# A change to a kernel

A Trainium2 kernel in raw Bass. Each change is traced through the code before it is run; then its result is given, and at the end why.

## The inputs

From the reference program:

~~~python
kernel_name = 'mk_gnn_preln_d4_gnn_r32_5a6da7'
~~~

The reference program's inputs, by name, type and shape:

~~~text
x: float32 [50000, 128]
src: int32 [25000]
dst: int32 [25000]
edge_attr_4: float32 [25000, 4]
L0_gnn_a_i: float32 [128]
L0_gnn_a_j: float32 [128]
L0_gnn_W: float32 [128, 128]
L1_gnn_agg_W: float32 [128, 128]
L1_gnn_agg_b: float32 [128]
L1_gnn_edge_W1: float32 [4, 128]
L1_gnn_edge_b1: float32 [128]
L1_gnn_edge_W2: float32 [128, 1]
L1_gnn_edge_b2: float32 [1]
L1_gnn_upd_W1: float32 [256, 128]
L1_gnn_upd_b1: float32 [128]
L1_gnn_upd_W2: float32 [128, 128]
L1_gnn_upd_b2: float32 [128]
L1_gnn_ln_g: float32 [128]
L1_gnn_ln_b: float32 [128]
L1_gnn_res_W: float32 [128, 128]
L2_gnn_W: float32 [128, 128]
L3_gnn_eps: float32 [1]
L3_gnn_W1: float32 [128, 256]
L3_gnn_b1: float32 [256]
L3_gnn_W2: float32 [256, 128]
L3_gnn_b2: float32 [128]
~~~

## The kernel

This version passes the check below. Parts that the changes do not touch are left out, as marked.

~~~python
from contextlib import ExitStack, contextmanager
import concourse.bass as bass
from concourse import mybir
F32 = mybir.dt.float32
BF16 = mybir.dt.bfloat16
I32 = mybir.dt.int32
ALU = mybir.AluOpType
ACT = mybir.ActivationFunctionType
N = 50000
E = 25000
D = 128
P = 125
ET = E // P
K = 4
EG = ET // K
NG = N // (P * K)
# ... lines 17 to 19 left out
W = 3
# ... lines 21 to 25 left out
class Steps:
    def __init__(self, eng, sem, base, passed, between=()):
        self.eng, self.sem, self.value, self.passed, self.between = eng, sem, base, passed, list(between)
    def __call__(self, ins):
        ins.then_inc(self.sem, 1)
        self.value = self.value + 1
        if self.between:
            self.between.pop(0)()
        self.eng.wait_ge(self.sem, self.value)
    def rest(self):
        for emit in self.between:
            emit()
# ... lines 38 to 47 left out
def roots(dve, step, s, last, lo, hi):
    step(last)
    dve.sem_inc(step.passed, 1)
    for k in range(lo, hi):
        last = dve.bn_aggr(s.mv[:, k, :], s.st[:, k, :])
    step(last)
    v, a, y = (x[:, lo:hi] for x in (s.v, s.a, s.y))
    step(dve.tensor_scalar(v, s.mv[:, lo:hi, 1], EPS, None, ALU.add))
    step(dve.tensor_scalar(a.bitcast(I32), v.bitcast(I32), 1, None, ALU.logical_shift_right))
    step(dve.tensor_scalar(y.bitcast(I32), a.bitcast(I32), -1.0, float(MAGIC), ALU.mult, ALU.add))
    for n in range(3):
        step(dve.scalar_tensor_tensor(a, y, -0.5, y, ALU.mult, ALU.mult))
        step(dve.tensor_tensor(a, a, v, ALU.mult))
        last = dve.scalar_tensor_tensor(y, a, 1.5, y, ALU.add, ALU.mult)
        if n < 2:
            step(last)
    return last
def minus_mean_over_root(dve, s, lo, hi):
    return dve.scalar_tensor_tensor(s.nmr[:, lo:hi], s.mv[:, lo:hi, 0], -1.0, s.y[:, lo:hi], ALU.mult, ALU.mult)
# ... lines 67 to 75 left out
def wait(eng, s, value):
    if not isinstance(value, int) or value > 0:
        eng.wait_ge(s, value)
def there(g, n):
    return not isinstance(g, int) or 0 <= g < n
def program(nc, stop, a, out):
    with ExitStack() as whole:
        bank = [whole.enter_context(nc.psum_tensor(f"bank{i}", [128, 512], F32)) for i in range(8)]
# ... lines 84 to 130 left out
        with semaphores(nc, whole, last=True) as sem:
# ... lines 132 to 137 left out
def semaphores(nc, whole, last=False):
    with ExitStack() as ctx:
# ... lines 140 to 148 left out
        with nc.Block() as block:
            def clear(eng, part):
                for s in list(known.values())[part::5]:
# ... lines 152 to 174 left out
def prepare(nc, a, sem, sb, bank, ident, dst_t, src_t, key_t, prev_t, end_t, add_t, row_t):
    with ExitStack() as ctx:
        loaded, made, step_s = sem("p_loaded"), sem("p_made"), sem("p_step")
# ... lines 178 to 180 left out
        spares = -(-ET // (W * K))
        spare = sb("spare", [P, spares * W * K], F32, ctx)
        isend = sb("isend", [P, ET], F32, ctx)
        tmp = sb("tmp", [P, ET], F32, ctx)
        with nc.Block() as block:
            @block.sync
            def _(sp):
                sp.dma_start(dst_t[:, :], a["dst_t"]).then_inc(loaded, 16)
                sp.dma_start(src_t[:, :], a["src_t"]).then_inc(loaded, 16)
                sp.dma_start(nxt_i[0:P - 1, :], a["dst_t"][1:P, :]).then_inc(loaded, 16)
                sp.dma_start(nxt_i[P - 1:P, 0:ET - 1], a["dst_t"][0:1, 1:ET]).then_inc(loaded, 16)
                sp.dma_start(nxt_i[P - 1:P, ET - 1:ET], a["dst_t"][P - 1:P, ET - 1:ET]).then_inc(loaded, 16)
                sp.dma_start(prev_i[:, 1:ET], a["dst_t"][P - 1:P, 0:ET - 1].broadcast_to([P, ET - 1])).then_inc(loaded, 16)
            @block.gpsimd
            def _(pool):
                pool.memset(ident[:, :], 0.0).then_inc(made, 1)
                pool.wait_ge(made, 1)
                pool.affine_select(out=ident[:, :], in_=ident[:, :], compare_op=ALU.not_equal, fill=1.0,
                                   base=0, pattern=[[-1, 128]], channel_multiplier=1).then_inc(made, 1)
                pool.iota(row_t[:, :], pattern=[[GC, EG], [1, K]], base=0, channel_multiplier=K)
                pool.iota(spare[:, :], pattern=[[0, spares], [P, W * K]], base=N,
                          channel_multiplier=1, allow_small_or_imprecise_dtypes=True).then_inc(made, 1)
            @block.vector
            def _(dve):
                step = Steps(dve, step_s, 0, None)
                dve.wait_ge(loaded, 96)
# ... lines 207 to 210 left out
                dve.wait_ge(made, 3)
                step(dve.tensor_scalar(tmp[:, :], prev_t[:, :], 1.0, ident[0:P, P - 1:P], ALU.add, ALU.mult))
# ... lines 213 to 215 left out
                step(dve.scalar_tensor_tensor(tmp[:, :], key_t[:, :], float(SKIP), isend[:, :], ALU.subtract, ALU.mult))
                step(dve.tensor_scalar(end_t[:, :], tmp[:, :], float(SKIP), None, ALU.add))
                step(dve.tensor_tensor(tmp[:, :], key_t[:, :], spare[:, 0:ET], ALU.subtract))
                step(dve.tensor_tensor(nxt[:, :], tmp[:, :], isend[:, :], ALU.mult))
                step(dve.tensor_tensor(add_t[:, :], nxt[:, :], spare[:, 0:ET], ALU.add))
def edge_rows(nc, a, sem, sb, bank, agg0, agg1, x3, means3, ends, h_dst, si, sj, src_p, dst_p, ew_t):
    with ExitStack() as ctx:
# ... lines 223 to 225 left out
        R = 4
# ... lines 227 to 229 left out
        ln = [Stats(t_, f"ln{b}", 2 * K) for b in range(2)]
# ... lines 231 to 237 left out
        b2 = t_("b2", [P, 1])
# ... lines 239 to 243 left out
        staged, stats, relued, dots, copied, step_s, hid_mm, hid_done, ew_mm = (
            sem("a_" + s) for s in ("staged", "stats", "relued", "dots", "copied", "step", "hid_mm", "hid_done", "ew_mm"))
# ... lines 246 to 248 left out
        with nc.Block() as block:
            @block.sync
            def _(sp):
# ... lines 252 to 259 left out
                sp.dma_start(b2[:, :], row("L1_gnn_edge_b2").broadcast_to([P, 1])).then_inc(consts, 16)
# ... lines 261 to 265 left out
                def supply(j, b, i):
                    wait(sp, hid_mm, j - 1)
# ... lines 268 to 273 left out
            def _(pool):
# ... lines 275 to 277 left out
                def gather(j, b, i):
                    wait(pool, relued, 2 * K * (j - R + 1))
# ... lines 280 to 290 left out
            def _(dve):
                dve.wait_ge(consts, 128)
                def dot(j, c):
                    def one(k, o, h, v):
                        ins = dve.scalar_tensor_tensor(junk[:, o + k, :], h, 1.0, v[:, :], ALU.mult, ALU.mult,
                                                       accum_out=sc[c][:, o + k:o + k + 1])
                        if o and k == K - 1:
                            ins.then_inc(dots, 1)
                    return ([lambda k=k: one(k, 0, h_dst[:, ds((j * K + k) * D, D)], ai) for k in range(K)]
                            + [lambda k=k: one(k, K, hs[c][:, k, :], aj) for k in range(K)])
                def scores(j, b, i, between=()):
                    c = b % 2
                    step = Steps(dve, step_s, j * STATS, passed, between)
                    dve.wait_ge(gathered[b], 128 * (i + 1))
                    for k in range(2 * K):
                        last = moments(dve, ln[c], k, xg[b][:, k, :])
                    step(roots(dve, step, ln[c], last, 0, 2 * K))
                    minus_mean_over_root(dve, ln[c], 0, 2 * K).then_inc(stats, 1)
                    step.rest()
                def group(j, b, i):
                    c = b % 2
                    dve.wait_ge(relued, 2 * K * (j + 1))
                    wait(dve, copied, j - 1)
                    if there(j + 2, EG):
                        scores(j + 2, (b + 2) % R, i + (b + 2) // R, dot(j, c))
                    else:
                        for emit in dot(j, c):
                            emit()
# ... lines 319 to 325 left out
            def _(act):
                act.wait_ge(consts, 128)
                def relu(j, b, i):
                    c = b % 2
                    act.wait_ge(stats, j + 1)
                    wait(act, dots, j - 1)
                    for k in range(2 * K):
                        o = h_dst[:, ds((j * K + k) * D, D)] if k < K else hs[c][:, k - K, :]
                        act.activation(o, xg[b][:, k, :], ACT.Relu, bias=ln[c].nmr[:, k:k + 1],
                                       scale=ln[c].rstd[:, k:k + 1]).then_inc(relued, 1)
# ... lines 336 to 339 left out
                act.activation(ew_t[:, :], bank[2][0:P, 0:ET], ACT.Sigmoid, bias=b2[:, 0:1])
# ... lines 341 to 357 left out
def softmax(nc, sem, sb, bank, ident, si, sj, dst_p, alpha, earlier, spare):
    with ExitStack() as ctx:
# ... lines 360 to 363 left out
        row = {n: t_("row_" + n, [1, 128]) for n in
               ("k0", "kl", "cont", "on", "g_on", "g_cont", "onb", "g_onb", "g_contb", "edge", "run", "enter", "rev")}
        step_s, rows_s, cols_s, e1, e2, made = (sem("s_" + n) for n in ("step", "rows", "cols", "e1", "e2", "made"))
        counts = {"step": 0, "t": 0}
        jobs = []
        with nc.Block() as block:
            @block.gpsimd
            def _(pool):
                pool.memset(earlier[:, :, :, :], 1.0).then_inc(made, 1)
                pool.wait_ge(made, 1)
# ... lines 374 to 376 left out
                last.then_inc(made, 1)
                pool.iota(spare[:, :], pattern=[[P, K]], base=N, channel_multiplier=1,
                          allow_small_or_imprecise_dtypes=True).then_inc(made, 1)
            @block.vector
            def _(dve):
                step = Steps(dve, step_s, 0, None)
# ... lines 383 to 396 left out
                step(dve.scalar_tensor_tensor(e[:, :], f[:, :], 0.01, f[:, :], ALU.mult, ALU.max))
# ... lines 398 to 400 left out
                step(dve.tensor_scalar(gate[:, :], same[:, :], 1.0, BIG, ALU.subtract, ALU.mult))
# ... lines 402 to 408 left out
                step(dve.tensor_tensor(r["on"], r["edge"], r["cont"], ALU.mult))
                step(dve.tensor_scalar(r["g_on"], r["on"], 1.0, BIG, ALU.subtract, ALU.mult))
                step(dve.tensor_scalar(r["g_cont"], r["cont"], 1.0, BIG, ALU.subtract, ALU.mult))
                step(dve.memset(r["g_contb"], -BIG))
                step(dve.tensor_copy(row["g_contb"][0:1, 0:P - 1], row["g_cont"][0:1, 1:P]))
                step(dve.tensor_scalar(r["onb"], r["edge"], 1.0, BIG, ALU.subtract, ALU.mult))
                step(dve.tensor_tensor(r["g_onb"], r["g_contb"], r["onb"], ALU.min))
                def back_max(x, res):
                    step(dve.tensor_tensor_scan(f2[:, ::-1], gate_b[:, ::-1], x[:, ::-1], -BIG, ALU.add, ALU.max))
                    to_row(row["edge"], f2[:, 0:1])
                    step(dve.tensor_tensor_scan(row["run"][0:1, P - 1::-1], row["g_onb"][0:1, P - 1::-1],
                                                row["edge"][0:1, P - 1::-1], -BIG, ALU.add, ALU.max))
                    step(dve.memset(r["enter"], -BIG))
                    step(dve.tensor_tensor(row["enter"][0:1, 0:P - 1], row["run"][0:1, 1:P], row["g_contb"][0:1, 0:P - 1], ALU.add))
                    to_col(row["enter"])
                    step(dve.tensor_tensor_scan(res[:, ::-1], gate_b[:, ::-1], x[:, ::-1], cols[:, 0:1], ALU.add, ALU.max))
                step(dve.tensor_tensor_scan(f[:, :], gate[:, :], e[:, :], -BIG, ALU.add, ALU.max))
                to_row(row["edge"], f[:, ET - 1:ET])
                step(dve.tensor_tensor_scan(r["run"], r["g_on"], r["edge"], -BIG, ALU.add, ALU.max))
                step(dve.memset(r["enter"], -BIG))
                step(dve.tensor_tensor(row["enter"][0:1, 1:P], row["run"][0:1, 0:P - 1], row["g_cont"][0:1, 1:P], ALU.add))
# ... lines 430 to 434 left out
                step(dve.tensor_tensor_scan(f[:, :], same[:, :], w[:, :], 0.0, ALU.mult, ALU.add))
                to_row(row["edge"], f[:, ET - 1:ET])
                step(dve.tensor_tensor_scan(r["run"], r["on"], r["edge"], 0.0, ALU.mult, ALU.add))
                step(dve.memset(r["enter"], 0.0))
                step(dve.tensor_tensor(row["enter"][0:1, 1:P], row["run"][0:1, 0:P - 1], row["cont"][0:1, 1:P], ALU.mult))
                to_col(row["enter"])
                step(dve.tensor_tensor_scan(f[:, :], same[:, :], w[:, :], cols[:, 0:1], ALU.mult, ALU.add))
                back_max(f, bk)
                step(dve.reciprocal(f[:, :], bk[:, :]))
                step(dve.tensor_tensor(alpha[:, :], w[:, :], f[:, :], ALU.mult))
# ... lines 445 to 449 left out
            def _(pe):
                for n, kind in enumerate(jobs):
# ... lines 452 to 456 left out
class Place:
# ... lines 458 to 462 left out
    def set(self, dve, g, b, half, t):
        wait(dve, self.placed[b % 2], 16 * self.n * half)
# ... lines 465 to 476 left out
def scatter_by_source(nc, a, sem, sb, bank, agg0, h_dst, alpha, src_p, earlier, spare, end_t, row_t, ends):
    with ExitStack() as ctx:
# ... lines 479 to 483 left out
        cnt, pick, diff = ([t_(f"{n}{b}", [P, K]) for b in range(2)] for n in ("cnt", "pick", "diff"))
# ... lines 485 to 487 left out
        keys_in = [sem(f"b_keys_in{b}") for b in range(2)]
# ... lines 489 to 493 left out
        with nc.Block() as block:
            @block.sync
            def _(sp):
                def load_keys(j, b, i):
                    wait(sp, msgs, j - 1)
                    sp.dma_start(keyrow[b][:, :], a["src_p"][ds(j * K, K), :].rearrange("(o k) p -> o (k p)", o=1)
                                 .broadcast_to([P, GC])).then_inc(keys_in[b], 16)
                over(sp, EG, 2, 1, load_keys)
            @block.gpsimd
            def _(pool):
                def scatter(j, b, i):
# ... lines 505 to 509 left out
                    wait(pool, added, 64 * j)
# ... lines 511 to 519 left out
            def _(dve):
                dve.tensor_copy(key[:, :], src_p[:, :]).then_inc(first, 1)
                dve.wait_ge(first, 1)
                def group(j, b, i):
                    place.set(dve, j, b, i, j * K)
                    step = Steps(dve, step_s, j * 4, passed)
                    wait(dve, summed, j - 1)
                    dve.wait_ge(keys_in[b], 16 * (i + 1))
                    for k in range(K):
                        t = j * K + k
                        dve.tensor_scalar(msg[b][:, k, :], h_dst[:, ds(t * D, D)], alpha[:, ds(t, 1)], None, ALU.mult)
# ... lines 531 to 533 left out
                    for k in range(K):
                        last = dve.scalar_tensor_tensor(junk[:, k, :], same[b][:, k, :], 1.0,
                                                        earlier[:, k, :, :].rearrange("p j q -> p (j q)"),
                                                        ALU.mult, ALU.mult, accum_out=cnt[b][:, k:k + 1])
                    step(last)
                    dve.tensor_scalar(pick[b][:, :], cnt[b][:, :], 0.5, None, ALU.is_lt)
                    step(dve.tensor_tensor(diff[b][:, :], key[:, ds(j * K, K)], spare[:, :], ALU.subtract))
                    step(dve.tensor_tensor(cnt[b][:, :], diff[b][:, :], pick[b][:, :], ALU.mult))
                    wait(dve, added, 64 * (j - 1))
                    dve.tensor_tensor(idx[b][:, :], cnt[b][:, :], spare[:, :], ALU.add).then_inc(indices, 1)
                over(dve, EG, 2, 1, group)
            @block.scalar
            def _(act):
                def sums_out(j, b, i):
                    act.wait_ge(summed, j + 1)
                    wait(act, added, 64 * (j - 1))
# ... lines 550 to 552 left out
            def _(pe):
                def sums(j, b, i):
                    pe.wait_ge(msgs, j + 1)
                    wait(pe, totals, j - 1)
# ... lines 557 to 562 left out
def layer0_nodes(nc, a, sem, sb, bank, ident, agg0, x1, node_rows, end_t, row_t, ends):
    with ExitStack() as ctx:
        t_ = lambda name, shape, dt=F32: sb("c_" + name, shape, dt, ctx)
        R = 6
# ... lines 567 to 574 left out
        loaded = [sem(f"c_loaded{b}") for b in range(R)]
# ... lines 576 to 581 left out
        with nc.Block() as block:
            @block.sync
            def _(sp):
                sp.dma_start(w[:, :], a["L0_gnn_W"]).then_inc(w_in, 16)
                def load(g, b):
                    sp.dma_start(ag[b][:, :, :], node_rows(agg0, g)).then_inc(loaded[b], 16)
                    sp.dma_start(x[b][:, :, :], node_rows(a["x"], g)).then_inc(loaded[b], 16)
# ... lines 589 to 599 left out
            def _(pe):
                def turn(g, b, i):
                    pe.wait_ge(loaded[b], 32 * (i + 1))
# ... lines 603 to 605 left out
                def product(g, b, i):
# ... lines 607 to 609 left out
                    wait(pe, act_done, g - 1)
# ... lines 611 to 618 left out
            def _(dve):
                dve.wait_ge(w_in, 16)
                dve.tensor_tensor(wi[:, :], w[:, :], ident[:, :], ALU.add).then_inc(w_made, 1)
                def evacuate(g, b, i):
                    dve.wait_ge(turned, g + 1)
                    wait(dve, mm, g - 1)
                    dve.tensor_copy(at[b % 2][:, :], bank[b % 2][:, 0:GC]).then_inc(turned_out, 1)
                def add_rows(g, b, i):
                    dve.wait_ge(act_done, g + 1)
                    wait(dve, stored[b], 16 * i)
                    dve.tensor_tensor(flat(z[b]), flat(y[b % 2]), flat(x[b]), ALU.add).then_inc(sums, 1)
                def group(g, b, i):
                    place.set(dve, g, b, R // 2 * i + b // 2, 2 * g + 2 - b % 2)
                    evacuate(g, b, i)
                    if there(g - 1, NG):
                        add_rows(g - 1, (b - 1) % R, i if b else i - 1)
                over(dve, NG, R, 1, group)
                add_rows(NG - 1, (NG - 1) % R, (NG - 1) // R)
            @block.scalar
            def _(act):
                def gelu(g, b, i):
                    act.wait_ge(mm, g + 1)
                    wait(act, sums, g - 1)
                    act.activation(flat(y[b % 2]), bank[2 + b % 2][0:P, 0:K * D], ACT.Gelu).then_inc(act_done, 1)
                over(act, NG, R, 1, gelu)
            @block.gpsimd
            def _(pool):
                over(pool, NG, 2, 1, lambda g, b, i: place.write(pool, g, b, passed))
                place.end(pool, NG)
def edges(nc, a, sem, sb, bank, layer, ident, x, agg, src_t, key_t, prev_t, to_t, ew_t, ends=None, ends_t=None):
    with ExitStack() as ctx:
        nm = f"e{layer}_"
# ... lines 651 to 658 stand in the diff
        to_i = [t_(f"to_i{b}", [P, K], I32) for b in three]
        keyrow = [t_(f"keyrow{b}", [P, GC], I32) for b in two]
        same = [t_(f"same{b}", [P, K, P]) for b in range(B)]
        carry = [t_(f"carry{b}", [P, K, P]) for b in range(B)]
        ln = [Stats(t_, f"ln{b}", 2 * K) for b in three] if layer == 3 else [Stats(t_, f"ln{b}", K) for b in two]
        msg = [t_(f"msg{b}", [P, K, D + 1]) for b in three]
        run = [t_(f"run{b}", [P, K, D + 1]) for b in range(B)]
        cnt = [t_(f"cnt{b}", [P, K]) for b in two]
        res = [t_(f"res{b}", [P, K, D]) for b in three]
        if layer == 1:
            h = [t_(f"h{b}", [P, K, D]) for b in two]
            ht = [t_(f"ht{b}", [D, GC]) for b in two]
            m = [t_(f"m{b}", [P, K, D]) for b in two]
            bias, part = t_("bias", [65, D]), t_("part", [65, D])
            split, ones = t_("split", [65, D], BF16), t_("ones", [65, P], BF16)
        if layer != 3:
            w = t_("w", [D, D])
        if layer == 2:
            rt = [t_(f"rt{b}", [D, GC]) for b in two]
        gathered = [sem(f"{nm}gathered{b}", pool=True) for b in ring]
        keys_in = [sem(f"{nm}keys_in{b}") for b in two]
        written = [sem(f"{nm}written{b}", pool=layer != 3) for b in three]
        passed = sem("passed")
        ready, from_set, to_set, step_s, stats, relued, matrices, run_mm, run_out, results = (
            sem(nm + s) for s in ("ready", "from_set", "to_set", "step", "stats", "relued", "matrices", "run_mm",
                                  "run_out", "results"))
# ... lines 685 to 689 left out
        if layer == 1:
            silued, msgs, made, made_s = (sem(nm + s) for s in ("silued", "msgs", "made", "made_s"))
# ... lines 692 to 694 left out
        with nc.Block() as block:
            @block.sync
            def _(sp):
# ... lines 698 to 702 left out
                def load_keys(j, b, i):
                    wait(sp, matrices, j - 1)
                    sp.dma_start(keyrow[b][:, :], a["dst_rows"][ds(j * K, K), :].rearrange("(o k) p -> o (k p)", o=1)
                                 .broadcast_to([P, GC])).then_inc(keys_in[b], 16)
                def store(j, b):
                    sp.wait_ge(results, j + 1)
                    sp.dma_start(agg[ds(j * GC, GC), :].rearrange("(p k) d -> p k d", k=K), res[b % W][:, :, :]).then_inc(written[b % W], 16)
# ... lines 710 to 713 left out
                if layer == 3:
# ... lines 715 to 719 left out
                    for s in three:
                        sp.wait_ge(written[s], 16 * len(range(s, EG, W)))
# ... lines 722 to 724 left out
            def _(pool):
                def gather(j, b):
                    wait(pool, relued, K * (j - R + 1))
# ... lines 728 to 734 left out
                def write(j, b):
                    pool.wait_ge(to_set, j + 1)
                    pool.sem_inc(passed, 1)
                    pool.wait_ge(results, j + 1)
                    pool.sem_inc(passed, 1)
                    for k in range(K):
                        to = bass.IndirectOffsetOnAxis(ap=to_i[b % W][:, k:k + 1], axis=0)
                        if layer == 2:
                            pool.indirect_dma_start(out=agg[:, :], out_offset=to, in_=res[b % W][:, k, :], in_offset=None,
                                                    compute_op=ALU.add).then_inc(written[b % W], 16)
                        else:
                            pool.indirect_dma_start(out=agg[:, :], out_offset=to, in_=res[b % W][:, k, :], in_offset=None,
                                                    bounds_check=N - 1, oob_is_err=False).then_inc(written[b % W], 16)
# ... lines 748 to 755 left out
                if layer != 3:
                    for j in range(EG - LAG, EG):
                        write(j, j % R)
                    for s in three:
                        pool.wait_ge(written[s], 64 * len(range(s, EG, W)))
            @block.vector
            def _(dve):
                def set_from(j, b):
                    dve.tensor_copy(from_i[b][:, :], src_t[:, ds(j * K, K)]).then_inc(from_set, 1)
                def set_to(j, b, i):
                    wait(dve, written[b % W], 64 * (2 * i + b // W))
                    dve.tensor_copy(to_i[b % W][:, :], to_t[:, ds(j * K, K)]).then_inc(to_set, 1)
                def normalize(j, b, i, between=()):
                    c = b % 2
                    step = Steps(dve, step_s, j * STATS, passed, between)
                    wait(dve, relued, K * (j - 1))
                    dve.wait_ge(gathered[b], 64 * (i + 1))
                    for k in range(K):
                        last = moments(dve, ln[c], k, xg[b][:, k, :])
                    step(roots(dve, step, ln[c], last, 0, K))
                    minus_mean_over_root(dve, ln[c], 0, K).then_inc(stats, 1)
                    step.rest()
                def pair_moments(c, i):
                    dve.wait_ge(gathered[c % R], 64 * (i + c // R + 1))
                    for k in range(K):
                        last = moments(dve, ln[(c + 1) // 2 % W], (0 if c % 2 else K) + k, xg[c % R][:, k, :])
                    return last
                def pair_roots(q, s, last, lo, hi, between):
                    step = Steps(dve, step_s, q * STATS, passed, between)
                    step(roots(dve, step, s, last, lo, hi))
                    minus_mean_over_root(dve, s, lo, hi).then_inc(stats, 1)
                    step.rest()
                def compare(j, b):
                    def one(k, matrix, keys, last):
                        t = j * K + k
                        ins = dve.tensor_scalar(matrix[b % B][:, k, :], keyrow[b % 2][:, k * P:(k + 1) * P], keys[:, ds(t, 1)], None, ALU.is_equal)
                        if last:
                            ins.then_inc(matrices, 1)
                        return ins
                    return [lambda k=k, m=m, y=y: one(k, m, y, k == K - 1 and m is carry)
                            for k in range(K) for m, y in ((same, key_t), (carry, prev_t))]
                def weigh(j, b):
                    dve.wait_ge(silued, j + 1)
# ... lines 799 to 848 stand in the diff
                    set_from(b, b)
                for msg_b in msg:
                    dve.memset(msg_b[:, :, D:D + 1], 1.0)
                for run_b in run:
                    last = dve.memset(run_b[:, :, :], 0.0)
                last.then_inc(ready, 1)
                if layer == 1:
                    dve.wait_ge(consts, n_consts)
                    bias_parts(dve, Steps(dve, made_s, 0, None), made, bias, part, split, ones)
                if layer == 3:
                    pair_roots(0, ln[0], pair_moments(0, 0), K, 2 * K, [])
                    set_from(R, 0)
# ... lines 861 to 868 stand in the diff
                    set_from(R, 0)
                    dve.wait_ge(keys_in[0], 16)
                    normalize(1, 1, 0, compare(0, 0))
                    normalize(2, 2, 0)
                if layer == 1:
# ... lines 874 to 881 stand in the diff
                def relu(j, c, i, k):
                    if layer == 3:
                        s, n, value = ln[(c + 1) // 2 % W], (0 if c % 2 else K) + k, R // 2 * i + (c + 1) // 2 + 1
                    else:
                        s, n, value = ln[c % 2], k, j + 1
                    if k == 0:
                        act.wait_ge(stats, value)
                    act.activation(h[c % 2][:, k, :] if layer == 1 else msg[c % W][:, k, 0:D], xg[c % R][:, k, :], ACT.Relu,
                                   bias=s.nmr[:, n:n + 1], scale=s.rstd[:, n:n + 1]).then_inc(relued, 1)
                def run_copy(j, b, k):
                    if layer == 3 and k == 0:
                        wait(act, results, j - B + 1)
                    act.wait_ge(run_mm, K * j + k + 1)
                    act.activation(run[b % B][:, k, :], run_at(k), ACT.Copy).then_inc(run_out, 1)
                def evacuate(j, b):
                    act.wait_ge(turned, j + 1)
                    if layer == 1:
                        act.activation(ht[b % 2][:, :], bank[b % 2][:, 0:GC], ACT.Copy).then_inc(turned_out, 1)
                    else:
                        act.activation(rt[b % 2][:, :], bank[6][:, 0:GC], ACT.Copy).then_inc(turned_out, 1)
# ... lines 902 to 904 left out
                def products(j, b, i):
                    wait(act, written[b % W], 64 * (2 * i + b // W))
                    act.wait_ge(mm, j + 1)
                    act.activation(flat(res[b % W]), bank[7][0:P, 0:K * D], ACT.Copy).then_inc(results, 1)
                def group(j, b, i):
                    before, b_before, i_before = j - 1, (b - 1) % R, (i if b else i - 1)
                    if layer == 2 and there(before, EG):
                        evacuate(before, b_before)
# ... lines 913 to 920 left out
                    if layer == 2 and there(before, EG):
                        products(before, b_before, i_before)
# ... lines 923 to 934 left out
            def _(pe):
# ... lines 936 to 938 left out
                if layer == 1:
                    pe.wait_ge(made, 1)
# ... lines 941 to 945 left out
                def linear(j, b, k):
                    o = bank[2 + b % 2]
                    if k == 0:
                        put_bias(pe, o, ones, split)
                        pe.wait_ge(turned_out, j + 1)
                    ins = pe.matmul(o[0:P, k * D:(k + 1) * D], ht[b % 2][:, k * P:(k + 1) * P], w[:, :],
                                    start=False, stop=(k == K - 1))
                    if k == K - 1:
                        ins.then_inc(mm, 1)
                def turn_runs(j, b):
                    pe.wait_ge(run_out, K * (j + 1))
                    for k in range(K):
                        last = pe.transpose(bank[6][:, k * P:(k + 1) * P], run[b % B][:, k, 0:D], ident[0:P, 0:P])
                    last.then_inc(turned, 1)
                def times_w(j, b, k):
                    if k == 0:
                        wait(pe, results, j)
                        pe.wait_ge(turned_out, j + 1)
                    ins = pe.matmul(bank[7][0:P, k * D:(k + 1) * D], rt[b % 2][:, k * P:(k + 1) * P], w[:, :],
                                    start=True, stop=True)
                    if k == K - 1:
                        ins.then_inc(mm, 1)
                def group(j, b, i):
# ... lines 969 to 976 left out
                    for k in range(K):
                        pe.matmul(run_at(k), same[b % B][:, k, :], msg[b % W][:, k, :], start=True, stop=False)
# ... lines 979 to 982 left out
                        before = run[b % B][:, k - 1, :] if k else run[(b - 1) % B][:, K - 1, :]
                        wait(pe, run_out, K * j + k)
                        pe.matmul(run_at(k), carry[b % B][:, k, :], before, start=False, stop=True).then_inc(run_mm, 1)
# ... lines 986 to 997 left out
def bias_parts(dve, step, made, row, part, split, ones):
    dve.memset(ones[:, :], 0.0)
    step(dve.memset(split[:, :], 0.0))
    for p in (0, 32, 64):
        dve.memset(ones[p:p + 1, :], 1.0)
    for p in (0, 32, 64):
        step(dve.tensor_copy(split[p:p + 1, :], row[p:p + 1, :]))
    for p in (32, 64):
        step(dve.tensor_tensor(part[p:p + 1, :], row[p:p + 1, :], split[p:p + 1, :], ALU.subtract))
        step(dve.tensor_copy(split[p:p + 1, :], part[p:p + 1, :]))
    step(dve.tensor_tensor(part[64:65, :], part[64:65, :], split[64:65, :], ALU.subtract))
    dve.tensor_copy(split[64:65, :], part[64:65, :]).then_inc(made, 1)
def put_bias(pe, o, ones, split):
    pe.matmul(o[0:P, 0:K * D].rearrange("p (k d) -> p k d", k=K), ones[:, :],
              split[:, :].rearrange("p (o d) -> p o d", o=1).broadcast_to([65, K, D]), start=True, stop=False)
def layer1_nodes(nc, a, sem, sb, bank, ident, x1, agg1, x2, x3, node_rows):
    with ExitStack() as ctx:
        t_ = lambda name, shape, dt=F32: sb("d_" + name, shape, dt, ctx)
        R = 10
# ... lines 1017 to 1020 left out
        b2 = t_("b2", [65, D])
        part = t_("part", [65, D])
        b2s = t_("b2s", [65, D], BF16)
        ones = t_("ones", [65, P], BF16)
# ... lines 1025 to 1031 left out
        early = [Stats(t_, f"early{b}", 2 * K) for b in two]
        ln = [Stats(t_, f"ln{b}", 2 * K) for b in two]
        loaded, stored = ([sem(f"d_{s}{b}") for b in ring] for s in ("loaded", "stored"))
        consts, b2_in, gains_in, made, made_s, first_s, step_s, normed, turned, evac, mm, silued, mo, stats, onormed, sums = (
            sem("d_" + s) for s in ("consts", "b2_in", "gains_in", "made", "made_s", "first_s", "step_s", "normed", "turned", "evac",
                                    "mm", "silued", "mo", "stats", "onormed", "sums"))
        passed = sem("passed")
        flat = lambda ap: ap.rearrange("p k d -> p (k d)")
        with nc.Block() as block:
            @block.sync
            def _(sp):
                def load(g, b):
                    sp.dma_start(x[b][:, :, :], node_rows(x1, g)).then_inc(loaded[b], 16)
                    sp.dma_start(ag[b][:, :, :], node_rows(agg1, g)).then_inc(loaded[b], 16)
# ... lines 1046 to 1054 left out
                sp.dma_start(b2[:, :], row("L1_gnn_upd_b2", 65)).then_inc(b2_in, 16)
# ... lines 1056 to 1071 left out
            def _(dve):
                def x_moments(g, b, s):
                    return [lambda k=k: moments(dve, s, k, x[b][:, k, :]) for k in range(K)]
                def group(g, b, i):
                    c = b % 2
                    lo, between = (0 if there(g + 5, NG) else K), []
                    if there(g + 6, NG):
                        dve.wait_ge(loaded[(b + 6) % R], 32 * (i + (b + 6) // R + 1))
                        between = x_moments(g + 6, (b + 6) % R, ln[1 - c])
                    step = Steps(dve, step_s, g * STATS, passed, between)
                    wait(dve, normed, g + 4 if there(g + 3, NG) else NG)
                    dve.wait_ge(mo, g + 1)
                    for k in range(K):
                        last = moments(dve, ln[c], K + k, bank[6 + c][0:P, k * D:(k + 1) * D])
                    step(roots(dve, step, ln[c], last, lo, 2 * K))
                    minus_mean_over_root(dve, ln[c], lo, 2 * K).then_inc(stats, 1)
                    step.rest()
                for g in range(4):
                    dve.wait_ge(loaded[g], 32)
                for g in range(4):
# ... lines 1092 to 1108 stand in the diff
                def normalize(g, b):
                    s, lo = (early[g // 2], g % 2 * K) if isinstance(g, int) and g < 4 else (ln[1 - b % 2], 0)
                    act.wait_ge(stats, max(g - 1, 1 + g // 2) if isinstance(g, int) else g - 1)
                    wait(act, turned, g - 1)
                    for k in range(K):
                        last = act.activation(h[b % 2][:, k, :], x[b][:, k, :], ACT.Relu,
                                              bias=s.nmr[:, lo + k:lo + k + 1], scale=s.rstd[:, lo + k:lo + k + 1])
                    last.then_inc(normed, 1)
                def evacuate(g, b):
                    c = b % 2
                    act.wait_ge(turned, g + 1)
                    act.activation(ht[b % H][:, :], bank[c][:, 0:GC], ACT.Copy)
                    act.activation(at[c][:, :], bank[2 + c][:, 0:GC], ACT.Copy).then_inc(evac, 1)
                def silu(g, b):
                    c = b % 2
                    act.wait_ge(mm, g + 1)
                    act.activation(ut[c][:, :], bank[4 + c][:, 0:GC], ACT.Silu, bias=b1[:, 0:1]).then_inc(silued, 1)
                def out_normalize(g, b):
                    c = b % 2
                    act.wait_ge(stats, g + 4)
                    wait(act, sums, 3 * (g - 1))
                    for k in range(K):
                        last = act.activation(yn[c][:, k, :], bank[6 + c][0:P, k * D:(k + 1) * D], ACT.Identity,
                                              bias=ln[c].nmr[:, K + k:K + k + 1], scale=ln[c].rstd[:, K + k:K + k + 1])
# ... lines 1133 to 1149 left out
            def _(pool):
                pool.wait_ge(gains_in, 32 * K)
                def finish(g, b, i):
                    c = b % 2
                    pool.wait_ge(onormed, g + 1)
                    pool.tensor_tensor(yn[c][:, :, :], yn[c][:, :, :], gain[:, :, :], ALU.mult).then_inc(sums, 1)
                    wait(pool, stored[b], 32 * i)
# ... lines 1157 to 1161 left out
            def _(pe):
# ... lines 1163 to 1175 left out
                def outer(g, b):
                    c = b % 2
                    o = bank[6 + c]
                    wait(pe, onormed, g - 1)
                    put_bias(pe, o, ones, b2s)
# ... lines 1181 to 1195 left out
                pe.wait_ge(made, 1)
                over(pe, NG, R, 2, group)
                outer(NG - 1, (NG - 1) % R)
def layer3_nodes(nc, a, sem, sb, bank, ident, x3, means3, ends_t, out, node_rows):
    with ExitStack() as ctx:
        t_ = lambda name, shape, dt=F32: sb("f_" + name, shape, dt, ctx)
        R, A = 12, 6
# ... lines 1203 to 1207 left out
        b2 = t_("b2", [65, D])
        part = t_("part", [65, D])
        b2s = t_("b2s", [65, D], BF16)
        ones = t_("ones", [65, P], BF16)
# ... lines 1212 to 1217 left out
        ln = [Stats(t_, f"ln{b}", 2 * K) for b in two]
        loaded = [sem(f"f_loaded{b}") for b in ring]
        stored = [sem(f"f_stored{b}") for b in short]
        gathered = [sem(f"f_gathered{b}", pool=True) for b in short]
        consts, rows_in, indices, made, made_s, step_s, stats, hs, normed, turned, rst, mm, relued2, mo, results, sums = (
            sem("f_" + s) for s in ("consts", "rows_in", "indices", "made", "made_s", "step_s", "stats", "hs", "normed",
                                    "turned", "rst", "mm", "relued2", "mo", "results", "sums"))
# ... lines 1225 to 1227 left out
        with nc.Block() as block:
            @block.sync
            def _(sp):
                def load(g, c):
                    sp.dma_start(x[c][:, :, :], node_rows(x3, g)).then_inc(loaded[c], 16)
# ... lines 1233 to 1240 left out
                sp.dma_start(b2[:, :], a["L3_gnn_b2"].rearrange("(o d) -> o d", o=1).broadcast_to([65, D])).then_inc(rows_in, 16)
# ... lines 1242 to 1251 left out
            def _(pool):
                def gather(g, b):
                    wait(pool, normed, g - A + 1)
# ... lines 1255 to 1268 left out
            def _(dve):
                def pair_moments(q, c):
                    return [lambda n=n: moments(dve, ln[c // 2 % 2], n, x[(c + n // K) % R][:, n % K, :])
                            for n in range(2 * K)]
                def wait_loaded(c, i):
                    for n in two:
                        dve.wait_ge(loaded[(c + n) % R], 16 * (i + (c + n) // R + 1))
                def set_index(g, c):
                    dve.tensor_copy(index[c % A][:, :], ends_t[:, ds(g * K, K)]).then_inc(indices, 1)
                def combine(g, c, i):
                    dve.wait_ge(hs, g + 1)
                    dve.wait_ge(gathered[c % A], 64 * (R // A * i + c // A + 1))
                    wait(dve, turned, g - 1)
                    dve.scalar_tensor_tensor(flat(rn[c % 2]), flat(h[c % 2]), eps1[:, 0:1], flat(ag[c % A]),
                                             ALU.mult, ALU.add).then_inc(normed, 1)
                    if there(g + A, NG):
                        set_index(g + A, c)
                def add_rows(g, c):
                    dve.wait_ge(results, g + 1)
                    dve.tensor_tensor(flat(z[c % A]), flat(z[c % A]), flat(x[c % R]), ALU.add).then_inc(sums, 1)
                def statistics(q, c, last, between):
                    s = ln[c // 2 % 2]
                    step = Steps(dve, step_s, q * STATS, passed, between)
                    step(roots(dve, step, s, last, 0, 2 * K))
                    minus_mean_over_root(dve, s, 0, 2 * K).then_inc(stats, 1)
                    step.rest()
                def pair(q, b, i):
                    g, c, between = 2 * q, 2 * b, []
                    for n in two:
                        if there(g - 4 + n, NG):
                            between.append(lambda n=n: add_rows(g - 4 + n, c - 4 + n))
                    if there(q + 3, NG // 2):
                        wait_loaded(c + 6, i)
                        between += pair_moments(q + 3, c + 6)[1:]
                    if there(q + 2, NG // 2):
                        statistics(q + 2, c + 4, pair_moments(q + 2, c + 4)[0](), between)
                    else:
                        for emit in between:
                            emit()
# ... lines 1308 to 1313 left out
                for emit in pair_moments(0, 0):
                    last = emit()
                statistics(0, 0, last, [])
                step = Steps(dve, made_s, 0, None)
                dve.wait_ge(rows_in, 32)
                step(dve.tensor_scalar(eps1[:, :], eps1[:, :], 1.0, None, ALU.add))
                bias_parts(dve, step, made, b2, part, b2s, ones)
                wait_loaded(2, 0)
                for emit in pair_moments(1, 2):
                    last = emit()
                wait_loaded(4, 0)
                statistics(1, 2, last, pair_moments(2, 4)[1:])
# ... lines 1326 to 1331 left out
            def _(act):
                def normalize(g, c, i):
                    s, lo = ln[c // 2 % 2], c % 2 * K
                    act.wait_ge(stats, R // 2 * i + c // 2 + 1)
                    wait(act, normed, g - 1)
# ... lines 1337 to 1340 left out
                def evacuate(g, c):
                    act.wait_ge(turned, g + 1)
                    wait(act, mm, g - 1)
                    act.activation(rt[c % 2][:, :], bank[c % 2][:, 0:GC], ACT.Copy).then_inc(rst, 1)
                def relu(g, c):
                    act.wait_ge(mm, g + 1)
                    wait(act, mo, g - 1)
                    act.activation(ut[c % 2][:, :], bank[2 + 2 * (c % 2)][:, 0:GC], ACT.Relu, bias=b1[:, 0:1])
                    act.activation(vt[c % 2][:, :], bank[3 + 2 * (c % 2)][:, 0:GC], ACT.Relu, bias=b1[:, 1:2]).then_inc(relued2, 1)
                def result(g, c, i):
                    act.wait_ge(mo, g + 1)
                    wait(act, stored[c % A], 16 * (R // A * i + c // A))
                    act.activation(flat(z[c % A]), bank[6 + c % 2][0:P, 0:K * D], ACT.Relu).then_inc(results, 1)
# ... lines 1354 to 1368 left out
            def _(pe):
# ... lines 1370 to 1374 left out
                def hidden(g, b):
                    pe.wait_ge(rst, g + 1)
                    wait(pe, relued2, g - 1)
                    pe.matmul(bank[2 + 2 * b][:, 0:GC], w1[:, 0:D], rt[b][:, :], start=True, stop=True)
                    pe.matmul(bank[3 + 2 * b][:, 0:GC], w1[:, D:2 * D], rt[b][:, :], start=True, stop=True).then_inc(mm, 1)
                def outer(g, b):
                    o = bank[6 + b]
                    wait(pe, results, g - 1)
                    put_bias(pe, o, ones, b2s)
# ... lines 1384 to 1398 left out
                pe.wait_ge(made, 1)
# ... lines 1400 to 1406 left out
def kernel(**inputs):
# ... lines 1408 to 1427 left out
    return r.results[0]["out_x"]
~~~

## The check

Each version is built for the chip and then run in the instruction-level simulator with its race detector on. The run must end, and the outputs must be finite and agree with the reference within bounds. A version can fail by a data race, a semaphore race, a deadlock, NaN or inf, wrong values, a read of memory that it has not written, or a refusal by the build. The simulator fills memory that was never written with NaN and refuses most reads of bytes that still belong to an earlier tile. The race detector takes semaphore waits and drains, with what follows from them, as order. Queue order serves between TensorE's matmuls and transposes, except in the row-tile case below; on another engine it does not order a compute instruction's write after an earlier compute instruction's read, whatever the distance. It also counts as data races, when nothing orders them, two engines on one PSUM bank and 32-partition quadrant, reads included; two matmuls from different row tiles of one tiling mode into one bank and quadrant; and two Pool instructions in which different Q7 cores both read or both write the same 16 partitions, the cores being counted from each operand's start partition. A wait on an engine's compute instruction covers its earlier compute instructions. Most reads of SBUF or PSUM bytes last written under another tensor's name are refused, padding included.

## Change 1, to the kernel above

~~~diff
--- before.py
+++ after.py
@@ -651,8 +651,7 @@
         t_ = lambda name, shape, dt=F32: sb(nm + name, shape, dt, ctx)
         R = 6
         LAG = 2 if layer == 2 else 1
-        AHEAD = 2 if layer == 3 else 1
-        B = AHEAD + 1
+        B = 3 if layer == 3 else 2
         ring, three, two = range(R), range(W), range(2)
         xg = [t_(f"xg{b}", [P, K, D]) for b in ring]
         from_i = [t_(f"from_i{b}", [P, K], I32) for b in ring]
@@ -799,50 +798,42 @@
                     for k in range(K):
                         last = dve.tensor_scalar(msg[b % W][:, k, 0:D], m[b % 2][:, k, :], ew_t[:, ds(j * K + k, 1)], None, ALU.mult)
                     last.then_inc(msgs, 1)
-                def counts(j, b):
+                def means(j, b):
                     c = b % 2
                     dve.wait_ge(run_out, K * (j + 1))
                     dve.tensor_scalar(cnt[c][:, :], run[b % B][:, :, D], 1.0, None, ALU.max).then_inc(out_s, 1)
                     dve.wait_ge(out_s, 2 * j + 1)
                     dve.reciprocal(cnt[c][:, :], cnt[c][:, :]).then_inc(out_s, 1)
-                def means(j, b):
                     dve.wait_ge(out_s, 2 * j + 2)
-                    def one(k):
-                        ins = dve.tensor_scalar(res[b % W][:, k, :], run[b % B][:, k, 0:D], cnt[b % 2][:, k:k + 1], None, ALU.mult)
-                        if k == K - 1:
-                            ins.then_inc(results, 1)
-                        return ins
-                    return [lambda k=k: one(k) for k in range(K)]
-                def group_means(j, b, i):
-                    wait(dve, written[b % W], 16 * (2 * i + b // W))
-                    return means(j, b)
+                    for k in range(K):
+                        last = dve.tensor_scalar(res[b % W][:, k, :], run[b % B][:, k, 0:D], cnt[c][:, k:k + 1], None, ALU.mult)
+                    last.then_inc(results, 1)
                 def group(j, b, i):
                     if there(j + R + 1, EG):
                         set_from(j + R + 1, (b + 1) % R)
-                    if there(j + AHEAD, EG):
-                        dve.wait_ge(keys_in[(b + AHEAD) % 2], 16 * (R // 2 * i + (b + AHEAD) // 2 + 1))
+                    if there(j + 1, EG):
+                        dve.wait_ge(keys_in[(b + 1) % 2], 16 * (R // 2 * i + (b + 1) // 2 + 1))
                     if layer == 2:
                         wait(dve, run_mm, K * j)
-                    between = compare(j + AHEAD, b + AHEAD) if there(j + AHEAD, EG) else []
-                    if layer == 3 and there(j - 1, EG):
-                        between += group_means(j - 1, (b - 1) % R, i if b else i - 1)
+                    between = compare(j + 1, b + 1) if there(j + 1, EG) else []
                     if layer == 3:
-                        last = pair_moments(b + 4, i) if there(j + 4, EG) else between.pop(0)()
+                        last = pair_moments(b + 4, i) if there(j + 4, EG) else None
                     if layer == 3 and b % 2 == 0 and there(j + 3, EG):
+                        last = last or between.pop(0)()
                         pair_roots(R // 2 * i + (b + 4) // 2, ln[(b + 4) // 2 % W], last, 0, 2 * K if there(j + 4, EG) else K, between)
                     elif layer != 3 and there(j + 3, EG):
                         normalize(j + 3, (b + 3) % R, i + (b + 3) // R, between)
                     else:
                         for emit in between:
                             emit()
-                    if layer == 3:
-                        counts(j, b)
-                    else:
+                    if layer != 3:
                         set_to(j, b, i)
                     if layer == 1:
-                        counts(j, b)
-                        for emit in means(j, b):
-                            emit()
+                        means(j, b)
+                    if layer == 3 and there(j - 1, EG):
+                        before, i_before = (b - 1) % R, i if b else i - 1
+                        wait(dve, written[before % W], 16 * (2 * i_before + before // W))
+                        means(j - 1, before)
                     if layer == 1 and there(j + 1, EG):
                         weigh(j + 1, (b + 1) % R)
                 for b in ring:
@@ -861,8 +852,7 @@
                     for b in (1, 2):
                         last = pair_moments(b, 0)
                     dve.wait_ge(keys_in[0], 16)
-                    dve.wait_ge(keys_in[1], 16)
-                    pair_roots(1, ln[1], last, 0, 2 * K, compare(0, 0) + compare(1, 1))
+                    pair_roots(1, ln[1], last, 0, 2 * K, compare(0, 0))
                     pair_moments(3, 0)
                 else:
                     normalize(0, 0, 0)
@@ -874,8 +864,8 @@
                     weigh(0, 0)
                 over(dve, EG, R, R, group)
                 if layer == 3:
-                    for emit in group_means(EG - 1, (EG - 1) % R, (EG - 1) // R):
-                        emit()
+                    dve.wait_ge(written[(EG - 1) % W], 16 * ((EG - 1) // W))
+                    means(EG - 1, (EG - 1) % R)
             @block.scalar
             def _(act):
                 act.wait_ge(ready, 1)
@@ -1092,17 +1082,18 @@
                     for k in range(K):
                         last = moments(dve, early[g // 2], g % 2 * K + k, x[g][:, k, :])
                 fifth, sixth = x_moments(4, 4, ln[1]), x_moments(5, 5, ln[0])
-                for n, (s, between) in enumerate(((early[0], []), (early[1], fifth[:-1] + sixth[:-1]), (ln[1], []))):
+                def first_stats(n, s, blocks, last, between):
                     step = Steps(dve, first_s, n * STATS, passed, between)
-                    step(roots(dve, step, s, last, 0, s.n if n < 2 else K))
-                    minus_mean_over_root(dve, s, 0, s.n if n < 2 else K).then_inc(stats, 1)
+                    step(roots(dve, step, s, last, 0, blocks))
+                    minus_mean_over_root(dve, s, 0, blocks).then_inc(stats, 1)
                     step.rest()
-                    if n == 0:
-                        dve.wait_ge(b2_in, 16)
-                        bias_parts(dve, Steps(dve, made_s, 0, None), made, b2, part, b2s, ones)
-                        for g in (4, 5):
-                            dve.wait_ge(loaded[g], 32)
-                    last = (fifth[-1], sixth[-1], lambda: None)[n]()
+                first_stats(0, early[0], 2 * K, last, [])
+                dve.wait_ge(b2_in, 16)
+                bias_parts(dve, Steps(dve, made_s, 0, None), made, b2, part, b2s, ones)
+                for g in (4, 5):
+                    dve.wait_ge(loaded[g], 32)
+                first_stats(1, early[1], 2 * K, fifth[0](), fifth[1:] + sixth[:-1])
+                first_stats(2, ln[1], K, sixth[-1](), [])
                 over(dve, NG, R, 6, group)
             @block.scalar
             def _(act):
~~~

### Trace

1. The hunks, in order.
 - Hunk 1, `edges`: `AHEAD` goes. `B = 3 if layer == 3 else 2` gives the sizes that `AHEAD + 1` gave, so `same`, `carry` and `run` keep their shapes.
 - Hunk 2: `counts` and `means` merge, touching `cnt`, `run`, `res`, `out_s`, `results`. `group_means` goes. `compare` runs one group ahead in every layer. Layer 3 calls `means(j - 1, before)` at the end of a group, and no longer `counts(j, b)`.
 - Hunk 3: the layer 3 prologue loses the `keys_in[1]` wait and `compare(1, 1)`.
 - Hunk 4: the tail writes the last `written` wait inline.
 - Hunk 5, `layer1_nodes`: the three-trip loop becomes `first_stats` calls, over `early`, `ln`, `first_s`, `stats`, `made`.

2. Key rows in layer 3. Does each compare still see loaded keys? Group j compares j+1 and waits `keys_in[(b + 1) % 2], 16 * (R // 2 * i + (b + 1) // 2 + 1)`. For j=0 the wait is slot 1, value 16. For j=5 it is slot 0, 16*(0+3+1)=64, the fourth load of slot 0, which is key 6. For j=6 (b=0, i=1) it is slot 1, 16*4=64, which is key 7. Key 0 is covered by the kept prologue wait, and key 1 by group 0, which replaces the removed wait. On reload, `wait(sp, matrices, j - 1)` asks for compares 0 to j-2, the last readers of that slot. Both directions are ordered.

3. Matrix slots. Group j writes `same[(b+1) % 3]` for index j+1, which PE read for index j-2. What orders that now that `counts(j, b)` is gone? Group j-1 ends with `means(j-2)`, whose `dve.wait_ge(run_out, K * (j + 1))` is K*(j-1) there. `run_copy(j-2, 3)` waits `run_mm` at K*(j-1), which the carry matmul of j-2 increments. For j=2: compare 3 writes slot 0; group 1 ran means(0), so `run_out` reached 4 and PE finished group 0. Groups 0 and 1 write slots 1 and 2 fresh. The slot index b+1=6 gives slot 0, matching 6i+6. The weaker wait is exactly enough, because the compare is also one group nearer.

4. Statistics slots. The removed wait may also have protected `nmr` and `rstd`, which ACT reads. In an even group j, `pair_roots` has q=(j+4)/2 and rewrites slot q%3, last used by pair q-3, which served relus j-3 and j-2. The preceding means(j-2) needs PE group j-2 complete, and that group's `same` matmul consumes `msg` written by relu(j-2). The PE wait on `relued` is left out, but the passing kernel's msg data flow runs through it and the change does not touch it. For j=2: q=3, slot 0, last used by relu 0; means(0) ran in group 1. For j=4: q=4, slot 1, relus 1 and 2; means(2) ran in group 3. This closes.

5. `run` and `cnt`. `run_copy(j)` at k=0 waits `results` at j-B+1=j-2, so means(j-3), the previous DVE reader of run slot j%3, is done. `cnt[j%2]` is rewritten by means(j) after the reads in means(j-2). Queue order does not serve here, but means(j-1) lies between, and its `dve.wait_ge(out_s, 2 * j + 1)` form waits on a DVE instruction issued after those reads, which covers them. Inside means the max, the reciprocal and the multiplies are separated by the two `out_s` waits. The Trainium skill's Vector engine page says such a same-engine read after write needs a semaphore, and both are there. The values run 1, 2, 3, 4 over j=0, 1 without a gap.

6. `res` reuse. Group j waits `written[before % W], 16 * (2 * i_before + before // W)`. For j=4: before=3, slot 0, value 16, store 0. For j=6: before=5, i_before=0, slot 2, value 16, store 2. For j=7: before=0, i=1, slot 0, value 32, stores 0 and 3. The tail has EG=50: index 49, slot 1, 16*16=256, and stores 1, 4, ..., 46 are sixteen. `means(49, 1)` uses run slot 1=49%3 and waits `run_out` 200. The numbers agree.

7. The `last` logic. Does any group feed None into `step`? `last` is None from j=46 on. Group 46 is even and there(49) holds, so `last = last or between.pop(0)()` takes the first compare of 47. Seven emits remain, the last one incrementing `matrices`. Position 0 to K-1 of the slot for q=25 was filled in group 45, and the step on the compare covers it. Group 47 is odd, group 48 has there(51) false, and both fall to the plain emit loop; group 49 has an empty list. In earlier groups `last` is an instruction object; the old `between.pop(0)()` path also returned one.

8. Could the new order hang? Group j's means(j-1) needs run_copy(j-1), hence compare j-1 (group j-2) and `results` at j-3 (means(j-4), group j-3). Relu(j+2) needs pair (j+3)//2, made in group j-1 or j-2. Every need lies in an earlier group. The old code waited in group j for `run_out` K*(j+1), so this wait is one group looser. SP's interleaving of key loads and stores is in left-out lines; store j-1 still follows from group j, and key j+1 is first needed one group later than before. Compare j-2 now comes in group j-3 instead of j-4, which delays a key reload by one group; nothing printed makes group j-3 depend on key j. No cycle appears.

9. Prologue: `pair_roots(1, ln[1], last, 0, 2 * K, compare(0, 0))` emits eight compares among fourteen steps. `matrices` becomes 1, group 0 makes it 2. PE for index j needs j+1, supplied by group j-1.

10. Layers 1 and 2. `means(j, b)` in layer 1 emits the same waits and instructions as the two old calls, after `set_to`, whose `written` wait guards `res`. Layer 2 keeps `wait(dve, run_mm, K * j)`, and its compare index was already j+1.

11. `layer1_nodes`. The old second trip started with `fifth[-1]()`; now `fifth[0]()` runs as the argument, after both `loaded` waits. The between list has 3+3 emits against fourteen steps. All four blocks of x[4] in `ln[1]` precede `sixth[-1]()`, and `step(last)` inside the third roots covers them. `step_s` for group 0 is untouched; `ln[0]` blocks 0 to 3 are full by then. `early` has size 2*K, so `blocks` equals `s.n`. Bases 0, STATS, 2*STATS and three `stats` increments are kept, and `made` is still set once after `b2_in`.

12. Remaining doubt: whether a left-out line names `AHEAD`. The printed uses are all removed, and an unseen one cannot be assumed. No PSUM access, shape or operand form is new. The riskiest changed accesses are the `same`/`carry` rewrite and the `nmr` rewrite with the one-group-later `run_out` wait; `dve.wait_ge(run_out, K * (j + 1))` in means(j-2) closes both. The forecast is that the version will pass.

Verdict before the run: it passes the check (chance of passing: 91 in 100).

### Result

The version passed the check.

## Why change 1 passed

A near version failed with a data race:

~~~text
RaceCondition: Single-core race (core 0)
WRITE(e3_same0) without proper synchronization with prior op READ(e3_same0) which is PE instruction #5411, but this WRITE is only synchronized with PE instructions through #5410.
Prior Instruction I-16593 :  PE Matmult wait:S[e3_relued]>=4 out=[dt.float32@bank4_set:[[512, 125], [1, 129]]] in=[dt.float32@e3_msg0_set:[[516, 125], [1, 129]], dt.float32@e3_same0_set:[[500, 125], [1, 125]]] start_tensor_calc=True stop_tensor_calc=False tile_size=(128, 128) tile_position=(0, 0) 
[cut]
~~~

From that version to this one:

~~~diff
--- before.py
+++ after.py
@@ -652,6 +652,5 @@
         R = 6
         LAG = 2 if layer == 2 else 1
-        AHEAD = 2 if layer == 3 else 1
-        B = AHEAD + 1
+        B = 3 if layer == 3 else 2
         ring, three, two = range(R), range(W), range(2)
         xg = [t_(f"xg{b}", [P, K, D]) for b in ring]
@@ -813,9 +812,9 @@
                     if there(j + R + 1, EG):
                         set_from(j + R + 1, (b + 1) % R)
-                    if there(j + AHEAD, EG):
-                        dve.wait_ge(keys_in[(b + AHEAD) % 2], 16 * (R // 2 * i + (b + AHEAD) // 2 + 1))
+                    if there(j + 1, EG):
+                        dve.wait_ge(keys_in[(b + 1) % 2], 16 * (R // 2 * i + (b + 1) // 2 + 1))
                     if layer == 2:
                         wait(dve, run_mm, K * j)
-                    between = compare(j + AHEAD, b + AHEAD) if there(j + AHEAD, EG) else []
+                    between = compare(j + 1, b + 1) if there(j + 1, EG) else []
                     if layer == 3:
                         last = pair_moments(b + 4, i) if there(j + 4, EG) else None
@@ -854,6 +853,5 @@
                         last = pair_moments(b, 0)
                     dve.wait_ge(keys_in[0], 16)
-                    dve.wait_ge(keys_in[1], 16)
-                    pair_roots(1, ln[1], last, 0, 2 * K, compare(0, 0) + compare(1, 1))
+                    pair_roots(1, ln[1], last, 0, 2 * K, compare(0, 0))
                     pair_moments(3, 0)
                 else:
~~~

The easiest break is the rewrite of `same` and `carry` in layer 3, because folding `counts(j, b)` into `means(j - 1, before)` makes the `run_out` wait one group older. Group j writes slot (j+1)%3, which PE last read for index j-2. Group j-1 ended with means(j-2), whose `dve.wait_ge(run_out, K * (j + 1))` is K*(j-1) there. Each copy waits for `run_mm`, which the carry matmul increments after the `same` matmul, so the readers are finished. At j=2, compare 3 writes slot 0 after group 1 waited for `run_out` 4.

The near version kept `AHEAD = 2`. Its group j wrote slot (j+2)%3, read for index j-1, while only means(j-2) had waited. At group 1, compare 3 writes slot 0 before means(0) at that group's end. The message fits: a WRITE of `e3_same0` against PE #5411, which reads `e3_msg0` and `e3_same0` with `wait:S[e3_relued]>=4`, so group 0. The message cuts off the writing instruction; that it is compare 3 is likely. `compare(j + 1, b + 1)` cures it. The earlier kernel also looked two ahead, but its group j-1 had ended with `counts`, whose `run_out` wait covered index j-1.

The rule is the check's: across engines, a write after a read needs a semaphore wait that covers the read. What the chip does was not run.

The trace in hindsight. The forecast was right. Step 3 decided it: it named the removed `counts(j, b)` wait and found the nearer compare index matched to it, which is what the near version lacks. Step 4 rested on a left-out PE wait on `relued`; the near version's message prints it for group 0, `wait:S[e3_relued]>=4`. Step 8 left SP's interleaving of loads and stores unseen, step 9 relied on an unseen PE wait on `matrices`, and step 12 left open a hidden use of `AHEAD`. The pass settles that none of these fails in the simulator.

To carry over. When a wait moves to a later group, recount for each ring slot which reader the last executed wait covers; the look-ahead of the writes must shrink by as many groups as the wait falls behind, unless the ring has a slot to spare or another wait ahead of the write covers the slot's last reader.
